# A change to a kernel

A Trainium2 kernel in raw Bass. Each change is traced through the code before it is run; then its result is given, and at the end why.

## The inputs

The reference program's inputs, by name, type and shape:

~~~text
x: float32 [256, 512]
src: int32 [4352]
dst: int32 [4352]
edge_weight: float32 [4352]
L0_gnn_W: float32 [512, 512]
L0_gnn_b: float32 [512]
L0_mix_W_qkv: float32 [512, 1536]
L0_mix_random_matrix: float32 [64, 32]
L0_mix_W_out: float32 [512, 512]
L0_mix_b_out: float32 [512]
L0_ffn_Wg: float32 [512, 8]
L0_ffn_bg: float32 [8]
L0_ffn_W1: float32 [8, 512, 64]
L0_ffn_b1: float32 [8, 64]
L0_ffn_W2: float32 [8, 64, 512]
L0_ffn_b2: float32 [8, 512]
L1_gnn_weight: float32 [512, 512]
L1_gnn_bias: float32 [512]
L1_mix_w_qkv: float32 [1536, 512]
L1_mix_b_qkv: float32 [1536]
L1_mix_w_proj: float32 [512, 512]
L1_mix_b_proj: float32 [512]
L1_mix_w_feat: float32 [256, 512]
L1_ffn_ln1_g: float32 [512]
L1_ffn_ln1_b: float32 [512]
L1_ffn_Wr: float32 [512, 64]
L1_ffn_codebook: float32 [64, 64]
L1_ffn_W1: float32 [64, 512, 64]
L1_ffn_b1: float32 [64, 64]
L1_ffn_W2: float32 [64, 64, 512]
L1_ffn_b2: float32 [64, 512]
L1_ffn_Ws1: float32 [512, 1024]
L1_ffn_bs1: float32 [1024]
L1_ffn_Ws2: float32 [1024, 512]
L1_ffn_bs2: float32 [512]
L1_ffn_ffln_g: float32 [512]
L1_ffn_ffln_b: float32 [512]
L1_ffn_Wf1: float32 [512, 64]
L1_ffn_bf1: float32 [64]
L1_ffn_Wf2: float32 [64, 512]
L1_ffn_bf2: float32 [512]
~~~

## The kernel

This version passes the check below. Parts that the changes do not touch are left out, as marked.

~~~python
from contextlib import ExitStack
import numpy as np
import concourse.bass as bass
from concourse import mybir
ALU = mybir.AluOpType
ACT = mybir.ActivationFunctionType
F32 = mybir.dt.float32
F32R = mybir.dt.float32r
F16 = mybir.dt.float16
I32 = mybir.dt.int32
U32 = mybir.dt.uint32
P = 128
T = 256
D = 512
NT = T // P
KT = D // P
# ... lines 17 to 42 left out
SLOTS = 4
# ... lines 44 to 59 left out
assert SLOTS == BODY and RAWS == BODY
# ... lines 61 to 93 left out
SERIES = {
    "b2_hi": B2, "b2_lo": B2, "shares_hi": SHARES, "shares_lo": SHARES, "fs": SECOND,
    "sq": SECOND, "sum": SECOND, "norm": PAIR, "nb": PAIR, "min": ELU, "exp": ELU,
    "bn": LN, "mv": LN, "var": LN, "rstd": LN, "xn": NORMS,
# ... lines 98 to 111 left out
    before = 0
# ... lines 113 to 117 left out
def nth(name, n):
    return series(name)[1] + n
# ... lines 120 to 125 left out
def gnn_kernel(nc, x, edges, stream, cols, small, bg, rows0, rows1, codebook, b2_0, b2_1, wf2, out):
    with ExitStack() as ctx:
# ... lines 128 to 130 left out
        def sem(name):
            name = series(name)[0]
            if name not in sems:
                sems[name] = ctx.enter_context(nc.semaphore(name))
            return sems[name]
        bank = [ctx.enter_context(nc.psum_tensor(f"bank{i}", [P, 512], F32)) for i in range(8)]
        raw = sb("raw", [P, RAWS, 2048])
        w_hi = [sb(f"w_hi{i}", [P, 2048], F32R) for i in range(SLOTS)]
        w_lo = [sb(f"w_lo{i}", [P, 2048], F32R) for i in range(SLOTS)]
# ... lines 140 to 142 left out
        base = sb("base", [P, NT, D])
        xn = sb("xn", [P, NT, D])
# ... lines 145 to 150 left out
        wide_hi = sb("wide_hi", [P, 2048], F32R)
        wide_lo = sb("wide_lo", [P, 2048], F32R)
        pick = wide_hi[0:64, 1536:1536 + 2 * P].rearrange("p (n t) -> p n t", n=2)
# ... lines 154 to 199 left out
        b2_hi, b2_rest = kf_hi[:, 0:D], kf_lo[0:REST_ROW2 + 1, 0:D]
        cT_hi, cT_again = qf_hi[:, 0:T], qf_lo[0:REST_ROW2 + 1, 0:T]
# ... lines 202 to 210 left out
        spare = SLOTS - 1
        hots = (adj_hi[:, :, :].rearrange("p a b -> p (a b)"), adj_lo[:, :, :].rearrange("p a b -> p (a b)"),
                st_hi[:, 0:4 * T], st_lo[:, 0:4 * T], w_hi[spare][:, 0:4 * T], w_hi[spare][:, 4 * T:8 * T],
                w_lo[spare][:, 0:4 * T], w_lo[spare][:, 4 * T:8 * T])
# ... lines 215 to 223 left out
        def values(t, tt, at=0, to=D // 2):
# ... lines 225 to 282 left out
        def _(pool):
# ... lines 284 to 287 left out
            pool.affine_select(out=ident[:, :], in_=ident[:, :], compare_op=ALU.not_equal, fill=1.0, base=0,
# ... lines 289 to 302 left out
            def base1():
                pool.wait_ge(sem("rows1_in"), 16)
                for n, row in enumerate((ROW_GNN1, ROW_PROJ1)):
                    for tt in range(NT):
# ... lines 307 to 310 left out
                        pool.tensor_tensor(base[:, tt, :], (base if n else xs)[:, tt, :], rows[:, row, :],
                                           ALU.add).then_inc(sem("base1"), 1)
# ... lines 313 to 331 left out
        def _(pe):
            def mm3(o, a_hi, a_lo, b_hi, b_lo, first, last):
                pe.matmul(o, a_hi, b_hi, start=first, stop=False)
                pe.matmul(o, a_hi, b_lo, start=False, stop=False)
                return pe.matmul(o, a_lo, b_hi, start=False, stop=last)
# ... lines 337 to 352 left out
            def token_parts(t_hi, t_lo, i, tt):
                return [(t_hi[:, kt * T + tt * P:kt * T + (tt + 1) * P], t_lo[:, kt * T + tt * P:kt * T + (tt + 1) * P],
                         w_hi[i % SLOTS][:, kt * D:(kt + 1) * D], w_lo[i % SLOTS][:, kt * D:(kt + 1) * D])
# ... lines 356 to 359 left out
            def turn(tag, tt, halved=False):
                pe.wait_ge(sem(f"{tag}_xn"), nth(f"{tag}_xn", tt + 1))
                for kt in range(KT):
                    b = bank[(4 if halved and kt >= KT // 2 else 6) + tt]
                    ins = pe.transpose(b[:, kt * P:(kt + 1) * P], xn[:, tt, kt * P:(kt + 1) * P], ident[:, :])
                ins.then_inc(sem(f"{tag}_turned"), 1)
            def tokens_out(tag, banks, i, tt, kts=range(KT)):
                weights_ready(pe, i)
                for kt in kts:
                    a = slice(kt * T + tt * P, kt * T + (tt + 1) * P)
                    b = slice(kt * D, (kt + 1) * D)
                    ins = mm3(bank[banks[tt]][:, :], xT_hi[:, a], xT_lo[:, a], w_hi[i % SLOTS][:, b],
                              w_lo[i % SLOTS][:, b], kt == 0, kt == KT - 1)
# ... lines 373 to 395 left out
            def query(m):
                pe.wait_ge(sem("ln0_lo"), nth("ln0_lo", 2))
                pe.wait_ge(sem("fold_lo"), nth("fold_lo", 2))
                for kt in range(KT):
                    a = slice(kt * 512 + m * P, kt * 512 + (m + 1) * P)
                    b = slice(kt * T, (kt + 1) * T)
                    ins = mm3(bank[2][:, m * T:(m + 1) * T], wide_hi[:, a], wide_lo[:, a], xT_hi[:, b], xT_lo[:, b],
# ... lines 403 to 405 left out
            def key(tt):
                pe.wait_ge(sem("fold_lo"), nth("fold_lo", 4))
                for kt in range(KT):
                    a = slice(kt * T + tt * P, kt * T + (tt + 1) * P)
                    b = slice(kt * 512 + T, kt * 512 + 2 * T)
                    ins = mm3(bank[3][:, tt * T:(tt + 1) * T], xT_hi[:, a], xT_lo[:, a], wide_hi[:, b],
                              wide_lo[:, b], kt == 0, kt == KT - 1)
                if tt == 1:
                    ins.then_inc(sem("k_done"), 1)
            def key_values(m):
# ... lines 416 to 418 left out
                for tt in range(NT):
                    a = slice(tt * T + m * P, tt * T + (m + 1) * P)
                    b = slice((2 * tt + m) * VW, (2 * tt + m + 1) * VW)
                    ins = mm3(bank[2 + m][:, 0:VW], kf_hi[:, a], kf_lo[:, a], v_hi[:, b], v_lo[:, b],
# ... lines 423 to 446 left out
            def aggregate(tag, part, tt, hs=(0, 1)):
                for h in hs:
                    a = slice(part * T + tt * P, part * T + (tt + 1) * P)
                    b = slice(h * D, (h + 1) * D)
                    ins = mm3(bank[tt][:, :], adj_hi[:, h, a], adj_lo[:, h, a], pr_hi[:, b], pr_lo[:, b],
# ... lines 452 to 455 left out
            for tt in range(NT):
                for m in range(2):
                    a = slice(m * T + tt * P, m * T + (tt + 1) * P)
                    b = slice(m * ZW, (m + 1) * ZW)
                    ins = mm3(z_banks[tt][m][:, 0:ZW], qf_hi[:, a], qf_lo[:, a], wide_hi[:, b], wide_lo[:, b], True, True)
# ... lines 461 to 473 left out
            def row_sum(b, n):
                pe.wait_ge(sem("picks"), 4)
                pe.matmul(b[:, :], pick[0:STACK, n, :], wide_hi[0:STACK, 1024:1024 + D], start=True, stop=False)
# ... lines 477 to 486 left out
            turn("ln1", 0)
            after_low(bank[3][:, :], mixes[1], "a", "z_lo", 2).then_inc(sem("ob_done"), 1)
            def spread(tag, g, n, lap=None):
                if g:
                    pe.wait_ge(sem(f"{tag}_act_lo"), at(nth(f"{tag}_act_lo", 2 * g - 2), lap, BODY))
                pe.wait_ge(sem("comb1_16"), 1)
                units = sel[:, n * P:(n + 1) * P] if lap is None else sel[:, bass.ds(lap * (2 * P) + n * P, P)]
                pe.matmul(bank[6 + g % 2][:, 0:T], units, combT16[:, :], start=True, stop=True)\
                  .then_inc(sem(f"{tag}_spread"), 1)
            def up_part(tag, i, g, j, mm):
                for kt in range(KT):
                    a = slice(kt * D + (2 * j + mm) * P, kt * D + (2 * j + mm + 1) * P)
                    b = slice(kt * T, (kt + 1) * T)
                    ins = mm3(bank[2 + j][:, mm * T:(mm + 1) * T], w_hi[i % SLOTS][:, a],
                              w_lo[i % SLOTS][:, a], xT_hi[:, b], xT_lo[:, b], kt == 0, kt == KT - 1)
                if mm == 1:
                    ins.then_inc(sem(f"{tag}_up"), 1)
            def up_half(tag, i, g, j, lap=None):
                weights_ready(pe, i, lap)
                if g:
                    pe.wait_ge(sem(f"{tag}_act"), at(nth(f"{tag}_act", 4 * g - 2 + 2 * j), lap, 2 * BODY))
                for mm in range(2):
                    up_part(tag, i, g, j, mm)
            def up(tag, i, routed, g, lap=None):
                for j in range(2):
                    up_half(tag, i, g, j, lap)
                    if routed and j == 0:
                        spread(tag, g, g - SHARED_GROUPS, lap)
            def down_part(i, g, tt, m, first, last=False):
                a = slice((g % 2) * 1024 + m * T + tt * P, (g % 2) * 1024 + m * T + (tt + 1) * P)
                b = slice(m * D, (m + 1) * D)
                return mm3(bank[tt][:, :], wide_hi[:, a], wide_lo[:, a], w_hi[i % SLOTS][:, b],
                           w_lo[i % SLOTS][:, b], first and m == 0, last)
            def down_half(tag, i, g, j, lap=None):
                pe.wait_ge(sem(f"{tag}_act_lo"), at(nth(f"{tag}_act_lo", 2 * g + j + 1), lap, BODY))
                for m in (2 * j, 2 * j + 1):
                    for tt in range(NT):
                        ins = down_part(i, g, tt, m, g == 0)
                ins.then_inc(sem(f"{tag}_down"), 1)
            def down(tag, i, g, lap=None):
# ... lines 527 to 534 stand in the diff
                    ins = pe.transpose(b[:, kt * P:(kt + 1) * P], xn[:, tt, kt * P:(kt + 1) * P], ident[:, :])
                    if kt == KT - 1 or tt and kt == KT // 2 - 1:
                        ins.then_inc(sem("sums_turned"), 1)
            def last_down(tag, i, g):
                weights_ready(pe, i)
# ... lines 540 to 560 stand in the diff
                for kt in range(KT):
                    a = slice(kt * T + tt * P, kt * T + (tt + 1) * P)
                    b = slice(SM_WG + kt * E0, SM_WG + (kt + 1) * E0)
                    ins = pe.matmul(bank[(4, 1)[tt]][:, 8:16], fb[:, a], smr[:, b], start=(kt == 0),
                                    stop=(kt == KT - 1))
                ins.then_inc(sem("lg0_done"), 1)
            pe.wait_ge(sem("x1"), 1)
            row_sum(bank[2], 1)
            logits0(0)
            weights_ready(pe, UP0)
            units = [token_parts(xT_hi, xT_lo, UP0, tt) for tt in range(NT)]
            pe.wait_ge(sem("ln1_hi"), nth("ln1_hi", 1))
            early(bank[2][:, :], units[0], "a", False)
            turn("ln1", 1)
            after_low(bank[2][:, :], units[0], "a", "ln1_lo", 1).then_inc(sem("ffn0_up"), 1)
            def turn_shares(tt):
                pe.wait_ge(sem("comb0"), tt + 1)
                pe.transpose(bank[(5, 4)[tt]][0:96, 0:P], comb[:, tt, 0:96], ident[:, :])\
                  .then_inc(sem("comb0_turned"), 1)
            pe.wait_ge(sem("x1"), 2)
            row_sum(bank[3], 1)
            logits0(1)
            pe.wait_ge(sem("ln1_hi"), nth("ln1_hi", 2))
            early(bank[3][:, :], units[1], "a", False)
            turn_shares(0)
            turn("h0", 0)
            after_low(bank[3][:, :], units[1], "a", "ln1_lo", 2).then_inc(sem("ffn0_up"), 1)
            turn_shares(1)
            def expert_bias(tt):
                a = slice(tt * P, (tt + 1) * P)
                pe.wait_ge(sem("b2_0_lo"), 1)
                pe.wait_ge(sem("shares0_lo"), tt + 1)
                pe.matmul(bank[tt][:, :], cT_hi[0:96, a], b2a[:, :], start=True, stop=False)
            weights_ready(pe, DOWN0)
            units = [[(wide_hi[:, m * T + tt * P:m * T + (tt + 1) * P], wide_lo[:, m * T + tt * P:m * T + (tt + 1) * P],
                       w_hi[DOWN0 % SLOTS][:, m * D:(m + 1) * D], w_lo[DOWN0 % SLOTS][:, m * D:(m + 1) * D])
                      for m in range(KT)] for tt in range(NT)]
            expert_bias(0)
            pe.wait_ge(sem("h0_hi"), nth("h0_hi", 1))
# ... lines 600 to 625 left out
            def turned_out(tag, banks, i):
                weights_ready(pe, i)
                for m in range(KT):
                    for kt in range(KT):
                        a = slice(kt * D + m * P, kt * D + (m + 1) * P)
                        b = slice(kt * T, (kt + 1) * T)
                        ins = mm3(bank[banks[m // 2]][:, (m % 2) * T:(m % 2 + 1) * T], w_hi[i % SLOTS][:, a],
                                  w_lo[i % SLOTS][:, a], xT_hi[:, b], xT_lo[:, b], kt == 0, kt == KT - 1)
# ... lines 634 to 637 left out
            def features(n, name, b):
                pe.wait_ge(sem(f"{name}_lo"), nth(f"{name}_lo", 2))
                for tt in range(NT):
                    for kt in range(KT):
                        a = slice(n * 1024 + kt * T + tt * P, n * 1024 + kt * T + (tt + 1) * P)
                        f = slice(ST_FEAT + kt * M1, ST_FEAT + (kt + 1) * M1)
                        ins = mm3(bank[b][:, tt * M1:(tt + 1) * M1], wide_hi[:, a], wide_lo[:, a], st_hi[:, f],
# ... lines 645 to 654 left out
            norms("k1", flat(xn), 0)
# ... lines 656 to 672 left out
            for m in range(2):
# ... lines 674 to 680 left out
                for tt in range(NT):
                    a = slice(tt * M1 + m * P, tt * M1 + (m + 1) * P)
                    b = slice(tt * D, (tt + 1) * D)
                    ins = mm3(bank[(6, 2)[m]][:, :], kf_hi[:, a], kf_lo[:, a], v_hi[:, b], v_lo[:, b], tt == 0,
# ... lines 685 to 689 left out
            for kt in range(KT):
                for m in range(2):
                    a = slice(m * D + kt * P, m * D + (kt + 1) * P)
                    b = slice(m * T, (m + 1) * T)
                    ins = mm3(bank[4 + kt // 2][:, (kt % 2) * T:(kt % 2 + 1) * T], xT_hi[:, a], xT_lo[:, a],
# ... lines 695 to 740 left out
            for j in range(2):
                for mm in range(2):
                    for tt in range(NT):
                        a = slice((2 * j + mm) * P, (2 * j + mm + 1) * P)
                        ins = pe.transpose(bank[6 + j][:, mm * T + tt * P:mm * T + (tt + 1) * P], xn[:, tt, a],
                                           ident[:, :])
                ins.then_inc(sem("ffn1_up"), 1)
            up_part("ffn1", FFN1 + 1, 1, 0, 1)
            for mm in range(2):
                up_part("ffn1", FFN1 + 1, 1, 1, mm)
            weights_ready(pe, FFN1 + 2)
            pe.wait_ge(sem("wf1_centred"), 1)
            for j in range(2):
                down_half("ffn1", FFN1 + 2, 0, j)
                if j == 0:
                    for tt in range(NT):
                        pe.wait_ge(sem("comb1"), tt + 1)
                        ins = pe.transpose(bank[4][:, tt * P:(tt + 1) * P], comb[:, tt, :], ident[:, :])
                    ins.then_inc(sem("comb1_turned"), 1)
            with pe.Fori(0, LAPS) as lap:
                for n in range(STEADY, STEADY + BODY):
                    kind, g = FFN1_ORDER[n]
                    if kind == "up":
                        up("ffn1", FFN1 + n, True, g, lap)
                    else:
                        down("ffn1", FFN1 + n, g, lap)
            last_down("ffn1", BLOCKS - 1, GROUPS - 1)
            def f1(tt, kts):
                for kt in kts:
                    if tt == 0:
                        pe.wait_ge(sem("sums_act"), 1)
                        pe.wait_ge(sem("sums_dve"), 1)
                    else:
                        pe.wait_ge(sem("sums_act"), 2 + kt // 2)
                    ins = pe.matmul(bank[2 + tt][0:64, 0:P], wf1s[:, kt, :],
                                    fa[:, kt * T + tt * P:kt * T + (tt + 1) * P], start=(kt == 0), stop=(kt == KT - 1))
                if kt == KT - 1:
                    ins.then_inc(sem("f1_done"), 1)
            def scales(tt):
                pe.wait_ge(sem("ln5_rstd"), nth("ln5_rstd", tt + 1))
                pe.matmul(bank[6 + tt][0:64, T:T + P], rstd[:, tt:tt + 1].to_broadcast([P, 64]), ident[:, :], start=True,
                          stop=True).then_inc(sem("f1_scales"), 1)
            def f2(b, tt, c0, c1):
                pe.wait_ge(sem("f1_silu"), tt + 1)
# ... lines 785 to 793 stand in the diff
            pe.wait_ge(sem("f2_ones"), 1)
            f2(4, 0, *halves_of[0])
            f2(6, 0, *halves_of[1])
            f2(5, 1, *halves_of[0])
            f2(7, 1, *halves_of[1])
        @block.scalar
        def _(act):
            act.dma_start(edge_i[:, 0:2, :], edges[:, 0:2, :]).then_inc(sem("ends_in"), 16)
            act.wait_ge(sem("mhalf_made"), 1)
            act.activation(warm[:, :], mhalf[:, :], ACT.Exp)
            def high_block(i, lap=None):
                r = raw_index(i)
                act.wait_ge(sem(f"raw_in{r % RAWS}"), at(raw_count(r), lap, 16))
                if i >= SLOTS:
                    event, n = last_use(i - SLOTS)
                    act.wait_ge(sem(event), at(nth(event, n), lap, BODY))
                act.activation(w_hi[i % SLOTS][:, :], raw[:, r % RAWS, :], ACT.Copy).then_inc(sem("hi_cut"), 1)
            def high_static():
                r = RAW_STATIC
                act.wait_ge(sem(f"raw_in{r % RAWS}"), nth(f"raw_in{r % RAWS}", 16 * (r // RAWS + 1)))
                act.activation(st_hi[:, :], raw[:, r % RAWS, 0:STATIC], ACT.Copy).then_inc(sem("static_hi_cut"), 1)
            def high(tag, o, i, wait, n, scale=1.0):
                act.wait_ge(sem(wait), nth(wait, n))
                act.activation(o, i, ACT.Copy, scale=scale).then_inc(sem(f"{tag}_hi"), 1)
            def high_turned(tag, o, tt):
                high(tag, tile_of(o, tt), tile_of_bank(6 + tt), f"{tag}_turned", tt + 1)
            def affine_ln4(tt, kts, o, event):
                for kt in kts:
                    b = bank[(6 if kt < KT // 2 else 4) + tt]
                    act.activation(o[:, kt * T + tt * P:kt * T + (tt + 1) * P], b[:, kt * P:(kt + 1) * P], ACT.Identity,
                                   scale=colsb[:, COL_LN_G + kt:COL_LN_G + kt + 1],
                                   bias=colsb[:, COL_LN_B + kt:COL_LN_B + kt + 1]).then_inc(sem(event), 1)
            def copy_units(tt):
                act.wait_ge(sem("units0"), tt + 1)
                act.activation(xn[:, tt, :], bank[2 + tt][:, :], ACT.Copy)\
                   .then_inc(sem("units0_full"), 1)
            def high_fold(n, h):
                high("fold", folded(wide_hi, n, h), bank[2 + 2 * n + h][:, :].rearrange("p (m c) -> p m c", m=2),
                     "fold_done", 2 * n + h + 1)
# ... lines 833 to 836 left out
            act.activation(ew_hi[:, :], ewf, ACT.Copy).then_inc(sem("ew_cut"), 1)
            act.wait_ge(sem("ew_cut"), 1)
            for j in range(ET):
                act.wait_ge(sem("hot_src"), j + 1)
                hot = hots[j % HOTS]
                ins = act.activation(hot[:, 2 * T:3 * T], f32(hot[:, T:2 * T]), ACT.Copy, scale=f32(ew_hi[:, j:j + 1]))
                if j in ACT_LO:
                    act.wait_ge(sem("ew_cut"), 2)
                    ins = act.activation(hot[:, 3 * T:4 * T], f32(hot[:, T:2 * T]), ACT.Copy, scale=ew_lo[:, j:j + 1])
# ... lines 846 to 857 left out
                if j == 22:
                    elu_exp("k", fb[:, 512:1024], xn[:, 0, :])
                if j == 23:
                    high("k", kf_hi[:, :], xn[:, 1, :], "k_f", 1)
# ... lines 862 to 864 left out
                if j == 30:
                    high("rows", wide_hi[0:STACK, 1024:1024 + D], rows[0:STACK, ROW_V1, :], "rows0_in", 16)
# ... lines 867 to 872 left out
            high("kv", wide_hi[:, 0:2 * ZW], fb[:, 0:2 * ZW], "ksums", 2)
# ... lines 874 to 879 left out
            for tt in range(NT):
                act.wait_ge(sem("ln1_turned"), nth("ln1_turned", tt + 1))
                act.activation(tile_of(fb, tt), tile_of_bank(6 + tt), ACT.Copy).then_inc(sem("ln1_full"), 1)
# ... lines 883 to 889 left out
            def hidden(tag, func, g, col, lap=None):
                for j in range(2):
                    act.wait_ge(sem(f"{tag}_up"), at(nth(f"{tag}_up", 2 * g + j + 1), lap, BODY))
                    if g:
                        act.wait_ge(sem(f"{tag}_act_lo"), at(nth(f"{tag}_act_lo", 2 * g - 1 + j), lap, BODY))
# ... lines 895 to 900 left out
            for tt in range(NT):
                high("shares0", cT_hi[0:96, tt * P:(tt + 1) * P], bank[(5, 4)[tt]][0:96, 0:P], "comb0_turned", tt + 1)
                high_turned("h0", wide_hi, tt)
# ... lines 904 to 912 left out
            for name, n, f, sq in (("k1", 0, fa, flat(xn)), ("q1", 1, fb, fa)):
# ... lines 914 to 918 left out
                for h in range(2):
                    a = slice(h * 512, (h + 1) * 512)
                    high(name, wide_hi[:, n * 1024 + h * 512:n * 1024 + (h + 1) * 512], f[:, a],
# ... lines 922 to 936 left out
            for tt in range(NT):
                high("v1", v_hi[:, tt * D:(tt + 1) * D], xn[:, tt, :], "v1_f", tt + 1)
# ... lines 939 to 947 left out
            for h in range(2):
                high("y1", v_hi[:, h * 512:(h + 1) * 512], bank[4 + h][:, :], "y1_turned", h + 1)
            for tt in range(NT):
                act.wait_ge(sem("ln4_turned"), nth("ln4_turned", tt + 1))
                affine_ln4(tt, range(KT // 2 if tt else 0, KT), xT_hi, "ln4_hi_act")
                affine_ln4(tt, range(KT // 2, KT), fb, "ln4_full_act")
            copy_units(0)
            act.wait_ge(sem("r_done"), nth("r_done", 1))
            act.activation(rT[:, :], bank[4][0:64, 0:T], ACT.Copy).then_inc(sem("rT"), 1)
            for tt in range(NT):
                act.wait_ge(sem("shift"), tt + 1)
                act.activation(base[:, tt, :], xs[:, tt, :], ACT.Identity, scale=gain[:, tt:tt + 1],
                               bias=shift[:, tt:tt + 1]).then_inc(sem("base2"), 1)
            copy_units(1)
            for tt in range(NT):
                act.wait_ge(sem("negmax1"), nth("negmax1", tt + 1))
                act.activation(wk[:, tt, 2:4], top[:, tt, 0:2], ACT.Exp, bias=wk[:, tt, 0:1],
                               accum_out=wk[:, tt, 1:2]).then_inc(sem("sum1"), 1)
            def ffn1_step(n, lap=None, cut=True):
                kind, g = FFN1_ORDER[n]
                if kind == "up":
                    hidden("ffn1", ACT.Silu, g, COL_B1, lap)
                if n == 0:
                    high_block(FFN1 + SLOTS - 1)
                if cut:
                    high_block(FFN1 + n + SLOTS, lap)
            for n in range(STEADY):
                ffn1_step(n)
            with act.Fori(0, LAPS - 1) as lap:
                for n in range(STEADY, STEADY + BODY):
                    ffn1_step(n, lap)
            for n in range(STEADY + (LAPS - 1) * BODY, len(FFN1_ORDER)):
                ffn1_step(n, None, FFN1 + n + SLOTS < BLOCKS)
                if n == STEADY + (LAPS - 1) * BODY:
                    act.wait_ge(sem("comb1_16"), 1)
                    act.activation(cT_again[0:E1, :], bank[4][0:E1, 0:T], ACT.Copy)
                    high("shares1", cT_hi[:, :], bank[4][:, 0:T], "comb1_16", 1)
                    act.wait_ge(sem("b2_1_in"), 16)
                    act.activation(b2_rest[E1:REST_ROW2 + 1, :], b2s[E1:REST_ROW2 + 1, 1, :], ACT.Copy)
# ... lines 987 to 994 stand in the diff
                               bank[(6, 4)[h] + tt][:, 2 * h * P:2 * (h + 1) * P].rearrange("p (k t) -> p k t", k=2),
                               ACT.Copy).then_inc(sem("sums_act"), 1)
            def copy_f1(tt):
                act.wait_ge(sem("f1_done"), tt + 1)
                act.activation(rows[0:64, 1, tt * P:(tt + 1) * P], bank[2 + tt][0:64, 0:P], ACT.Copy)\
                   .then_inc(sem("f1_copied"), 1)
            def silu(tt):
                act.wait_ge(sem("f1_scaled"), tt + 1)
                act.wait_ge(sem("f1_bias"), 1)
# ... lines 1004 to 1014 stand in the diff
        @block.vector
        def _(dve):
# ... lines 1017 to 1022 stand in the diff
                dve.wait_ge(sem(f"{tag}_bn"), nth(f"{tag}_bn", tt + 1))
                dve.bn_aggr(mv[:, tt, :], st[:, tt, 0:6 * n_parts]).then_inc(sem(f"{tag}_mv"), 1)
                dve.wait_ge(sem(f"{tag}_mv"), nth(f"{tag}_mv", tt + 1))
                if tag == "ln3":
                    dve.tensor_scalar(ve2[:, tt:tt + 1], mv[:, tt, 1:2], 1.0 + LN_EPS, LN_EPS * LN_EPS, ALU.mult,
                                      ALU.add).then_inc(sem("normed_var"), 1)
                dve.tensor_scalar(ve[:, tt:tt + 1], mv[:, tt, 1:2], LN_EPS, None, ALU.add)\
                   .then_inc(sem(f"{tag}_var"), 1)
            def normalize(tag, tile, tt, out):
                dve.wait_ge(sem(f"{tag}_rstd"), nth(f"{tag}_rstd", tt + 1))
                dve.tensor_scalar(out, tile, mv[:, tt, 0:1], rstd[:, tt:tt + 1], ALU.subtract,
                                  ALU.mult).then_inc(sem(f"{tag}_xn"), 1)
            def low(tag, o, i, hi, n=1):
                dve.wait_ge(sem(f"{tag}_hi"), nth(f"{tag}_hi", n))
                dve.tensor_tensor(o, i, f32(hi), ALU.subtract).then_inc(sem(f"{tag}_lo"), 1)
            def low_turned(tag, lo, hi, tt):
                low(tag, tile_of(lo, tt), tile_of_bank(6 + tt), tile_of(hi, tt), tt + 1)
            def low_block(i, lap=None):
                dve.wait_ge(sem("hi_cut"), at(i + 1, lap, BODY))
                dve.tensor_tensor(w_lo[i % SLOTS][:, :], raw[:, raw_index(i) % RAWS, :],
                                  f32(w_hi[i % SLOTS][:, :]), ALU.subtract).then_inc(sem("raw_used"), 1)
            def low_half(i, h):
                a = slice(h * 1024, (h + 1) * 1024)
                dve.wait_ge(sem("hi_cut"), i + 1)
                ins = dve.tensor_tensor(w_lo[i % SLOTS][:, a], raw[:, raw_index(i) % RAWS, a],
                                        f32(w_hi[i % SLOTS][:, a]), ALU.subtract)
                if h:
                    ins.then_inc(sem("raw_used"), 1)
            def low_static():
                dve.wait_ge(sem("static_hi_cut"), 1)
                dve.tensor_tensor(st_lo[:, :], raw[:, RAW_STATIC % RAWS, 0:STATIC], f32(st_hi[:, :]),
                                  ALU.subtract).then_inc(sem("raw_used"), 1)
            x_tiles = [xs[:, tt, :] for tt in range(NT)]
            xn_tiles = [xn[:, tt, :] for tt in range(NT)]
            fa_tiles = [fa[:, tt * D:(tt + 1) * D] for tt in range(NT)]
            dve.memset(ones32[:, :], 1.0).then_inc(sem("ones32_made"), 1)
            dve.wait_ge(sem("ones32_made"), 1)
            dve.tensor_copy(ones[:, :], ones32[:, 0:1].to_broadcast([P, P])).then_inc(sem("ones_made"), 1)
            def set_columns():
# ... lines 1062 to 1089 left out
            def low_fold(n, h):
                low("fold", folded(wide_lo, n, h), bank[2 + 2 * n + h][:, :].rearrange("p (m c) -> p m c", m=2),
                    folded(wide_hi, n, h), 2 * n + h + 1)
            for j in range(ET):
# ... lines 1094 to 1107 left out
                if j == 26:
                    dve.wait_ge(sem("pidx_made"), 1)
                    for a in (0, REST_ROW):
                        dve.tensor_scalar(pcol[a:a + 32, 4:5], pcol[a:a + 32, 0:1], -float(a), None,
                                          ALU.add).then_inc(sem("picks"), 1)
# ... lines 1113 to 1129 left out
                if j == 21:
                    dve.wait_ge(sem("q_exp"), 1)
                    dve.scalar_tensor_tensor(out=fb[:, 0:512], in0=bank[2][:, :], scalar=0.0, in1=fa[:, 512:1024],
                                             op0=ALU.max, op1=ALU.add).then_inc(sem("q_f"), 1)
# ... lines 1134 to 1137 left out
                if j == 23:
                    dve.wait_ge(sem("k_exp"), nth("k_exp", 1))
                    dve.scalar_tensor_tensor(out=xn[:, 1, :], in0=bank[3][:, :], scalar=0.0, in1=xn[:, 0, :],
                                             op0=ALU.max, op1=ALU.add).then_inc(sem("k_f"), 1)
                if j == 24:
                    low("k", kf_lo[:, :], xn[:, 1, :], kf_hi[:, :])
# ... lines 1144 to 1160 left out
            low("kv", wide_lo[:, 0:2 * ZW], fb[:, 0:2 * ZW], wide_hi[:, 0:2 * ZW])
            low("rows", wide_hi[REST_ROW:STACK, 1024:1024 + D], rows[REST_ROW:STACK, ROW_V1, :],
                wide_hi[REST_ROW:STACK, 1024:1024 + D])
            low("pr_b", pr_lo[:, D:2 * D], bank[7][:, :], pr_hi[:, D:2 * D])
            for tt in range(NT):
# ... lines 1166 to 1168 left out
                for m in range(2):
                    dve.tensor_scalar(nrm[:, tt, 4 * m:4 * m + 4], z_banks[tt][m][:, 256:ZW], NORM_EPS, None,
                                      ALU.add).then_inc(sem("nrm"), 1)
# ... lines 1172 to 1176 left out
                for m in range(2):
                    ins = dve.tensor_tensor(xn[:, tt, m * 256:(m + 1) * 256].rearrange("p (h f) -> p h f", h=4),
# ... lines 1179 to 1187 left out
            def mixed0(tt):
                event = ("agg0_done", "agg0b_done")[tt]
                dve.wait_ge(sem(event), nth(event, 1))
                dve.scalar_tensor_tensor(out=base[:, tt, :], in0=bank[tt][:, :], scalar=degr[:, tt:tt + 1],
                                         in1=xs[:, tt, :], op0=ALU.mult, op1=ALU.add).then_inc(sem("mixed0"), 1)
# ... lines 1193 to 1197 left out
            for tt in range(NT):
# ... lines 1199 to 1201 left out
                dve.tensor_tensor(xs[:, tt, :], bank[2 + tt][:, :], base[:, tt, :], ALU.add).then_inc(sem("x1"), 1)
# ... lines 1203 to 1229 left out
            def gate_pick(tt):
                dve.wait_ge(sem("lg0_done"), nth("lg0_done", tt + 1))
                dve.tensor_tensor(lg[:, tt, 0:E0], bank[(4, 1)[tt]][:, 8:16], bgs[:, :],
                                  ALU.add).then_inc(sem("lg0"), 1)
# ... lines 1234 to 1244 left out
            def gated_units(tt):
# ... lines 1246 to 1248 left out
                dve.scalar_tensor_tensor(out=xn[:, tt, :].rearrange("p (e c) -> p e c", e=E0),
# ... lines 1250 to 1263 left out
            low_turned("h0", wide_lo, wide_hi, 0)
            gated_units(1)
            low_shares0(1)
            def hidden(tag, g, routed, lap=None):
                for j in range(2):
# ... lines 1269 to 1271 left out
                    if g:
                        dve.wait_ge(sem(f"{tag}_act_lo"), at(nth(f"{tag}_act_lo", 2 * g - 1 + j), lap, BODY))
# ... lines 1274 to 1281 left out
                    else:
                        dve.tensor_scalar(wide_hi[:, o], fa[:, a], SHARED_SCALE, None, ALU.mult)\
                           .then_inc(sem(f"{tag}_act_hi"), 1)
                        dve.wait_ge(sem(f"{tag}_act_hi"), nth(f"{tag}_act_hi", 2 * g + j + 1))
                        dve.scalar_tensor_tensor(out=wide_lo[:, o], in0=fa[:, a], scalar=SHARED_SCALE,
                                                 in1=f32(wide_hi[:, o]), op0=ALU.mult, op1=ALU.subtract)\
                           .then_inc(sem(f"{tag}_act_lo"), 1)
# ... lines 1289 to 1291 left out
                    dve.tensor_copy(wide_hi[:, o], fb[:, a]).then_inc(sem(f"{tag}_act_hi"), 1)
                    dve.wait_ge(sem(f"{tag}_act_hi"), at(nth(f"{tag}_act_hi", 2 * g + j + 1), lap, BODY))
                    dve.tensor_tensor(wide_lo[:, o], fb[:, a], f32(wide_hi[:, o]), ALU.subtract)\
                       .then_inc(sem(f"{tag}_act_lo"), 1)
            low_block(5)
            for tt in range(NT):
                dve.wait_ge(sem("ffn0_out"), tt + 1)
                dve.tensor_tensor(xs[:, tt, :], bank[tt][:, :], xs[:, tt, :], ALU.add).then_inc(sem("x2"), 1)
                stats("ln2", x_tiles[tt], tt, "x2", tt + 1)
                if tt == 0:
                    low_turned("h0", wide_lo, wide_hi, 1)
# ... lines 1303 to 1314 left out
            dve.tensor_tensor(colsb[0:64, COL_BF1:COL_BF1 + 1], colsb[0:64, COL_BF1:COL_BF1 + 1], bank[4][0:64, 0:1],
                              ALU.add).then_inc(sem("f1_bias"), 1)
# ... lines 1317 to 1325 left out
            def expert_rows():
                dve.wait_ge(sem("pidx_made"), 1)
                dve.tensor_copy(pcol[0:64, 2:3], pcol[0:64, 0:1])
                dve.tensor_scalar(pcol[64:P, 2:3], pcol[64:P, 0:1], -64.0, None, ALU.add).then_inc(sem("pmod"), 1)
# ... lines 1330 to 1333 left out
            for name, n, f, sq, col in (("k1", 0, fa, flat(xn), COL_BK), ("q1", 1, fb, fa, COL_BQ)):
                dve.wait_ge(sem(f"{name}_done"), nth(f"{name}_done", 1))
                for m in range(2):
                    dve.tensor_scalar(f[:, m * T:(m + 1) * T], bank[2 + 2 * n][:, m * T:(m + 1) * T],
                                      colsb[:, col + m:col + m + 1], None, ALU.add).then_inc(sem(f"{name}_f"), 1)
                if n == 0:
                    expert_rows()
                for h in range(2):
                    a = slice(h * 512, (h + 1) * 512)
                    o = slice(n * 1024 + h * 512, n * 1024 + (h + 1) * 512)
                    low(name, wide_lo[:, o], f[:, a], wide_hi[:, o], h + 1)
                dve.wait_ge(sem(f"{name}_sq"), nth(f"{name}_sq", 2))
                dve.tensor_tensor(sq[:, 0:512], sq[:, 0:512], sq[:, 512:1024], ALU.add).then_inc(sem(f"{name}_sum"), 1)
                dve.wait_ge(sem(f"{name}_sum"), nth(f"{name}_sum", 1))
                dve.tensor_tensor(sq[:, 0:T], sq[:, 0:T], sq[:, T:2 * T], ALU.add).then_inc(sem(f"{name}_sum"), 1)
# ... lines 1349 to 1358 left out
            for tt in range(NT):
                dve.wait_ge(sem("v1_done"), nth("v1_done", tt + 1))
                dve.tensor_tensor(xn[:, tt, :], bank[4 + tt][:, :], rows[:, ROW_V1, :], ALU.add)\
                   .then_inc(sem("v1_f"), 1)
            for tt in range(NT):
                a = slice(tt * D, (tt + 1) * D)
                low("v1", v_lo[:, a], xn[:, tt, :], v_hi[:, a], tt + 1)
            negative_norms(1, "q1")
            low_block(9)
            def denominator(tt):
# ... lines 1369 to 1371 left out
                dve.tensor_tensor_reduce(q, q, bank[7][:, 0:M1], M1 ** -0.5, DENOM_EPS, ALU.mult, ALU.add,
# ... lines 1373 to 1375 left out
            def mixed1(tt):
                dve.wait_ge(sem("agg1_done"), nth("agg1_done", tt + 1))
                dve.wait_ge(sem("base1"), 4)
                dve.tensor_tensor(base[:, tt, :], bank[tt][:, :], base[:, tt, :], ALU.add).then_inc(sem("mixed1"), 1)
# ... lines 1380 to 1392 left out
            def affine_ln4(tt, o, event):
                for kt in range(KT // 2):
                    dve.tensor_scalar(o[:, kt * T + tt * P:kt * T + (tt + 1) * P],
                                      bank[6 + tt][:, kt * P:(kt + 1) * P], colsb[:, COL_LN_G + kt:COL_LN_G + kt + 1],
                                      colsb[:, COL_LN_B + kt:COL_LN_B + kt + 1], ALU.mult, ALU.add)\
# ... lines 1398 to 1405 left out
            for tt in range(NT):
# ... lines 1407 to 1409 left out
                dve.scalar_tensor_tensor(out=xs[:, tt, :], in0=bank[2 + tt][:, :], scalar=degr[:, tt:tt + 1],
                                         in1=base[:, tt, :], op0=ALU.mult, op1=ALU.add).then_inc(sem("x3"), 1)
# ... lines 1412 to 1418 left out
                dve.tensor_scalar(xn[:, tt, :], xs[:, tt, :], mv[:, tt, 0:1], rstd2[:, tt:tt + 1], ALU.subtract,
# ... lines 1420 to 1425 left out
            for tt in range(NT):
                dve.wait_ge(sem("ln3_rstd"), nth("ln3_rstd", tt + 1))
                dve.tensor_scalar(gain[:, tt:tt + 1], rstd[:, tt:tt + 1], 1.0, None, ALU.add)
# ... lines 1429 to 1432 left out
            dve.scalar_tensor_tensor(out=wf1s[:, :, :], in0=bank[0][:, 0:64].unsqueeze(1).to_broadcast([P, KT, 64]),
                                     scalar=-1.0 / D, in1=wf1s[:, :, :], op0=ALU.mult, op1=ALU.add)\
# ... lines 1435 to 1442 left out
            def ffn1_step(n, lap=None, cut=True):
# ... lines 1444 to 1446 left out
                if cut:
                    low_block(FFN1 + n + SLOTS, lap)
            low_block(12)
            hidden("ffn1", 0, False)
            for tt in range(NT):
                dve.wait_ge(sem("sum1"), nth("sum1", tt + 1))
                dve.reciprocal(wk[:, tt, 4:5], wk[:, tt, 1:2]).then_inc(sem("score1"), 1)
                dve.wait_ge(sem("score1"), nth("score1", tt + 1))
                dve.tensor_scalar(wk[:, tt, 5:7], wk[:, tt, 2:4], wk[:, tt, 4:5], None, ALU.mult)\
                   .then_inc(sem("weights1"), 1)
                dve.wait_ge(sem("weights1"), tt + 1)
                dve.wait_ge(sem("topf1"), nth("topf1", tt + 1))
                for k, c in enumerate((comb, comb2)):
                    dve.tensor_scalar(c[:, tt, :], iota2[:, :], topf[:, tt, k:k + 1], wk[:, tt, 5 + k:6 + k],
                                      ALU.is_equal, ALU.mult).then_inc(sem("picked"), 1)
                dve.wait_ge(sem("picked"), 2 * tt + 2)
                dve.tensor_tensor(comb[:, tt, :], comb[:, tt, :], comb2[:, tt, :], ALU.add).then_inc(sem("comb1"), 1)
            low_block(13)
            spread_halves(1, bank[4])
            hidden("ffn1", 1, False)
            for n in range(STEADY):
                low_block(FFN1 + n + SLOTS)
            with dve.Fori(0, LAPS - 1) as lap:
                for n in range(STEADY, STEADY + BODY):
                    ffn1_step(n, lap)
            for n in range(STEADY + (LAPS - 1) * BODY, len(FFN1_ORDER)):
                ffn1_step(n, None, FFN1 + n + SLOTS < BLOCKS)
                if n == STEADY + (LAPS - 1) * BODY:
                    low("shares1", cT_hi[E1:P, :], bank[4][E1:P, 0:T], cT_hi[E1:P, :])
                    dve.wait_ge(sem("b2_1_hi"), nth("b2_1_hi", 1))
                    dve.tensor_tensor(b2_rest[REST_ROW2:REST_ROW2 + 1, :], b2s[REST_ROW2:REST_ROW2 + 1, 1, :],
                                      f32(b2_rest[REST_ROW2:REST_ROW2 + 1, :]), ALU.subtract)
                    low("b2_1", b2_rest[0:E1, :], b2s[0:E1, 0, :], b2_hi[0:E1, :])
                    dve.tensor_scalar(cT_again[E1:REST_ROW2, :], ones32[E1:REST_ROW2, 0:1].to_broadcast([32, T]), 0.0, None,
                                      ALU.mult).then_inc(sem("shared_row"), 1)
                    dve.wait_ge(sem("shared_row"), 1)
                    for a in (E1, REST_ROW2):
                        dve.tensor_scalar(cT_again[a:a + 1, :], ones32[a:a + 1, 0:1].to_broadcast([1, T]), SHARED_SCALE, None,
                                          ALU.mult).then_inc(sem("shared_row"), 1)
            def copy_turned(tt):
                dve.wait_ge(sem("sums_turned"), tt + 1)
                dve.tensor_copy(fa[:, 2 * T:4 * T].rearrange("p (k t) -> p k t", k=2)[:, :, tt * P:(tt + 1) * P],
                                bank[4 + tt][:, 2 * P:4 * P].rearrange("p (k t) -> p k t", k=2))\
                   .then_inc(sem("sums_dve"), 1)
            def scaled(tt):
                dve.wait_ge(sem("f1_copied"), tt + 1)
# ... lines 1493 to 1513 stand in the diff
    return m.reshape(KT, P, -1).transpose(1, 0, 2).reshape(P, -1)
def interleaved(m):
    e, h, c = m.shape
    return m.reshape(e, h // UNITS, UNITS, c).transpose(1, 0, 2, 3).reshape(e * h, c)
def kernel(**inputs):
    import concourse.bacc as bacc
    from concourse.bass_utils import run_bass_kernel_spmd
    w = {k: np.asarray(v) for k, v in inputs.items()}
    qkv0, qkv1 = w["L0_mix_W_qkv"], w["L1_mix_w_qkv"]
    blocks = [
        qkv0[:, 0:D].T, qkv0[:, D:2 * D].T, qkv0[:, 2 * D:], w["L0_gnn_W"].T, w["L0_mix_W_out"],
        w["L0_ffn_W1"].transpose(1, 0, 2).reshape(D, E0 * DFF), w["L0_ffn_W2"].reshape(E0 * DFF, D), w["L1_gnn_weight"],
        qkv1[0:D].T, qkv1[D:2 * D].T, qkv1[2 * D:].T, w["L1_mix_w_proj"].T,
    ]
    ws1, ws2, w1, w2 = w["L1_ffn_Ws1"], w["L1_ffn_Ws2"], w["L1_ffn_W1"], w["L1_ffn_W2"]
    for kind, g in FFN1_ORDER:
        if g < SHARED_GROUPS:
            blocks.append(ws1[:, g * D:(g + 1) * D] if kind == "up" else ws2[g * D:(g + 1) * D])
        else:
            e = slice((g - SHARED_GROUPS) * D // DFF, (g - SHARED_GROUPS + 1) * D // DFF)
            blocks.append(interleaved(w1[e].transpose(0, 2, 1)).T if kind == "up" else interleaved(w2[e]))
    static = np.zeros((P, 2048), np.float32)
    static[:, ST_FEAT:ST_RF] = blocks_of(w["L1_mix_w_feat"].T)
    static[:, ST_RF:ST_F] = blocks_of(w["L1_ffn_Wr"])
    static[:, ST_F:ST_F + KT * 64] = blocks_of(w["L1_ffn_Wf1"])
    packed = [blocks_of(b) for b in blocks]
    for n in range(UNSPLIT):
        packed[n] = packed[n].reshape(P, KT, KT, P).transpose(0, 2, 1, 3).reshape(P, -1)
    packed.insert(RAW_STATIC, static)
    cols = np.zeros((P, COLS), np.float32)
    rows0, b2_0 = np.zeros((STACK, D), np.float32), np.zeros((96, D), np.float32)
    for a in (0, REST_ROW):
        rows0[a], rows0[a + 1], rows0[a + UNIT_ROW] = w["L0_gnn_b"], w["L0_mix_b_out"], w["L0_ffn_b1"].reshape(E0 * DFF)
    for a in (0, 32, 64):
        b2_0[a:a + E0] = w["L0_ffn_b2"]
    b2_1 = np.zeros((P, 2, D), np.float32)
    for a in (0, E1):
        b2_1[a:a + E1, 0] = w["L1_ffn_b2"]
    b2_1[E1, 1] = b2_1[REST_ROW2, 1] = w["L1_ffn_bs2"]
# ... lines 1553 to 1580 left out
~~~

## The check

Each version is built for the chip and then run in the instruction-level simulator with its race detector on. The run must end, and the outputs must be finite and agree with the reference within bounds. A version can fail by a data race, a semaphore race, a deadlock, NaN or inf, wrong values, a read of memory that it has not written, or a refusal by the build. The simulator fills memory that was never written with NaN and refuses most reads of bytes that still belong to an earlier tile.

## Change 1, to the kernel above

~~~diff
--- before.py
+++ after.py
@@ -527,8 +527,8 @@
                 weights_ready(pe, i, lap)
                 for j in range(2):
                     down_half(tag, i, g, j, lap)
-            def turn_sums(tt):
-                for kt in range(KT):
+            def turn_sums(tt, kts):
+                for kt in kts:
                     if kt == 0 or tt and kt == KT // 2:
                         pe.wait_ge(sem("sums"), tt + 1 + kt // 2)
                     b = bank[(6 if kt < KT // 2 else 4) + tt]
@@ -540,21 +540,27 @@
                 pe.wait_ge(sem("b2_1_lo"), nth("b2_1_lo", 1))
                 pe.wait_ge(sem("shares1_lo"), nth("shares1_lo", 1))
                 pe.wait_ge(sem("shared_row"), 3)
-                def biases(tt):
+                def biases(tt, last=False):
                     a = slice(tt * P, (tt + 1) * P)
                     pe.matmul(bank[tt][:, :], cT_hi[:, a], b2_hi[:, :], start=False, stop=False)
-                    pe.matmul(bank[tt][:, :], cT_again[:, a], b2_rest[:, :], start=False, stop=False)
+                    return pe.matmul(bank[tt][:, :], cT_again[:, a], b2_rest[:, :], start=False, stop=last)
+                def second_tile(o, c0, c1, opens):
+                    for m in range(KT):
+                        a = slice((g % 2) * 1024 + m * T + P, (g % 2) * 1024 + m * T + 2 * P)
+                        b = slice(m * D + c0, m * D + c1)
+                        ins = mm3(o, wide_hi[:, a], wide_lo[:, a], w_hi[i % SLOTS][:, b], w_lo[i % SLOTS][:, b],
+                                  opens and m == 0, opens and m == KT - 1)
+                    return ins
                 biases(0)
-                for tt in range(NT):
-                    for m in range(KT):
-                        if tt == 1 and m == KT // 2:
-                            turn_sums(0)
-                        if tt == 0 and m % 2 == 0:
-                            pe.wait_ge(sem(f"{tag}_act_lo"), nth(f"{tag}_act_lo", 2 * g + m // 2 + 1))
-                        ins = down_part(i, g, tt, m, False, m == KT - 1)
-                    ins.then_inc(sem(f"{tag}_out"), 1)
-                    if tt == 0:
-                        biases(1)
+                for m in range(KT):
+                    if m % 2 == 0:
+                        pe.wait_ge(sem(f"{tag}_act_lo"), nth(f"{tag}_act_lo", 2 * g + m // 2 + 1))
+                    ins = down_part(i, g, 0, m, False, m == KT - 1)
+                ins.then_inc(sem(f"{tag}_out"), 1)
+                second_tile(bank[1][:, 0:D // 2], 0, D // 2, False)
+                biases(1, True).then_inc(sem(f"{tag}_out"), 1)
+                turn_sums(0, range(KT))
+                second_tile(bank[5][:, 0:D // 2], D // 2, D, True).then_inc(sem(f"{tag}_out"), 1)
             pe.wait_ge(sem("mixed0"), NT)
             def logits0(tt):
                 pe.wait_ge(sem("ln1_full"), tt + 1)
@@ -785,9 +791,11 @@
                 pe.matmul(bank[b][:, 0:c1 - c0], fb[:, tt * P:(tt + 1) * P], wf2s[:, c0:c1], start=True,
                           stop=True).then_inc(sem("f2_done"), 1)
             halves_of = ((0, D // 2), (D // 2, D))
-            f1(0, range(KT))
-            turn_sums(1)
+            turn_sums(1, range(KT // 2))
+            f1(0, range(KT // 2))
             scales(0)
+            turn_sums(1, range(KT // 2, KT))
+            f1(0, range(KT // 2, KT))
             f1(1, range(KT))
             scales(1)
             pe.wait_ge(sem("wf2_in"), 32)
@@ -987,8 +995,7 @@
                     high("b2_1", b2_hi[:, :], b2s[:, 0, :], "b2_1_in", 16)
             def copy_sums(tt):
                 act.wait_ge(sem("ffn1_out"), tt + 1)
-                for a in (slice(0, D // 2), slice(D // 2, D)) if tt else (slice(0, D),):
-                    act.activation(xn[:, tt, a], bank[tt][:, a], ACT.Copy).then_inc(sem("sums"), 1)
+                act.activation(xn[:, tt, :], bank[tt][:, :], ACT.Copy).then_inc(sem("sums"), 1)
             def copy_turned(tt, h):
                 act.wait_ge(sem("sums_turned"), tt + 1 + (h if tt else 0))
                 act.activation(fa[:, 2 * h * T:2 * (h + 1) * T].rearrange("p (k t) -> p k t", k=2)[:, :, tt * P:(tt + 1) * P],
@@ -1004,11 +1011,11 @@
                 act.activation(fb[0:64, tt * P:(tt + 1) * P], rows[0:64, 0, tt * P:(tt + 1) * P], ACT.Silu,
                                bias=colsb[0:64, COL_BF1:COL_BF1 + 1]).then_inc(sem("f1_silu"), 1)
             copy_sums(0)
+            copy_sums(1)
             copy_turned(0, 0)
-            copy_sums(1)
-            copy_f1(0)
             copy_turned(1, 0)
             copy_turned(1, 1)
+            copy_f1(0)
             silu(0)
             copy_f1(1)
             silu(1)
@@ -1017,6 +1024,9 @@
             def stats(tag, tile, tt, event, n, parts=((0, D),)):
                 n_parts = len(parts)
                 for h, (c0, c1) in enumerate(parts):
+                    if h:
+                        residual(1, 0, D // 2)
+                        last_sums()
                     dve.wait_ge(sem(event), nth(event, n + h))
                     ins = dve.bn_stats(st[:, tt, 6 * h:6 * h + 6], tile[:, c0:c1])
                 ins.then_inc(sem(f"{tag}_bn"), 1)
@@ -1493,21 +1503,27 @@
                 dve.wait_ge(sem("f1_scales"), tt + 1)
                 dve.tensor_tensor(rows[0:64, 0, tt * P:(tt + 1) * P], bank[6 + tt][0:64, T:T + P],
                                   rows[0:64, 1, tt * P:(tt + 1) * P], ALU.mult).then_inc(sem("f1_scaled"), 1)
-            def residual(tt):
+            def residual(tt, c0, c1):
                 dve.wait_ge(sem("base2"), 2)
-                dve.tensor_tensor(base[:, tt, :], base[:, tt, :], xn[:, tt, :], ALU.add).then_inc(sem("base3"), 1)
+                dve.tensor_tensor(base[:, tt, c0:c1], base[:, tt, c0:c1], xn[:, tt, c0:c1], ALU.add)\
+                   .then_inc(sem("base3"), 1)
+            def last_sums():
+                dve.wait_ge(sem("sums"), 2)
+                dve.wait_ge(sem("ffn1_out"), 3)
+                dve.tensor_tensor(xn[:, 1, D // 2:D], bank[5][:, 0:D // 2], xn[:, 1, D // 2:D],
+                                  ALU.add).then_inc(sem("sums"), 1)
             stats("ln5", xn_tiles[0], 0, "sums", 1)
-            residual(0)
+            residual(0, 0, D)
             copy_turned(0)
             stats("ln5", xn_tiles[1], 1, "sums", 2, ((0, D // 2), (D // 2, D)))
             scaled(0)
             dve.wait_ge(sem("ln5_rstd"), nth("ln5_rstd", 2))
-            residual(1)
+            residual(1, D // 2, D)
             scaled(1)
             for n, (b, tt, c0, c1) in enumerate(((4, 0, 0, D // 2), (6, 0, D // 2, D), (5, 1, 0, D // 2),
                                                  (7, 1, D // 2, D))):
                 dve.wait_ge(sem("f2_done"), n + 1)
-                dve.wait_ge(sem("base3"), tt + 1)
+                dve.wait_ge(sem("base3"), n if tt else 1)
                 dve.tensor_tensor(xs[:, tt, c0:c1], bank[b][:, 0:c1 - c0], base[:, tt, c0:c1],
                                   ALU.add).then_inc(sem("y_done"), 1)
 def blocks_of(m):
~~~

### Trace

1. The hunks in order.
- `turn_sums` takes `kts`; banks 6/7 for kt 0-1, banks 4/5 for kt 2-3; semaphores `sums`, `sums_turned`.
- `last_down`: tile 1 is split by columns. Columns 0:256 accumulate in bank 1, while the last group's columns 256:512 go to bank 5, columns 0:256. `biases(1)` moves after the first part. `ffn1_out` gets 3 increments instead of 2.
- PE tail: `turn_sums(1)` and `f1(0)` are each cut in two around `scales(0)`.
- ACT: `copy_sums(1)` becomes one copy with one increment, and `copy_f1(0)` moves later.
- DVE: `stats` calls `residual(1, 0, D // 2)` and `last_sums()` before its second part. `residual` takes columns, `last_sums` is new, and the `base3` waits change.

2. Arithmetic of tile 1. Bank 1 already holds the earlier groups over all 512 columns. `second_tile(bank[1][:, 0:D // 2], 0, D // 2, False)` adds m = 0..3 with no start. `a` runs from (g%2)*1024 + m*256 + 128 for 128 columns, which is what `down_part` has at tt=1; `b` is m*512 to m*512+256. `biases(1, True)` then adds both bias products on all 512 columns and closes with stop. The other call takes `b` from m*512+256 to (m+1)*512, starts at m=0 and stops at m=3 in bank 5. Bank 1's right half plus bank 5 is the full sum, with no bias counted twice.

3. Could the start in bank 5 clear another group's bits? The Trainium skill's PSUM page puts the zero region at one bank on the written quadrants, so bank 1 keeps its bits. No other PE write goes to bank 5 before the read: `turn_sums(0, ...)` uses 6 and 4, `turn_sums(1, range(KT // 2))` uses 7, `f1` uses 2, `scales(0)` uses 6.

4. Is bank 5 free at `second_tile`? Its last printed readers are the ACT `affine_ln4` copies for tile 1, whose results feed FFN1. PE later uses `xT_hi` through all the groups, and the ACT queue has long moved past those reads: the final `act_lo` waits depend on later ACT work. The region is old by a whole FFN.

5. Values of `ffn1_out`: 1 after tile 0, 2 at the last bias of tile 1, 3 after bank 5. All come from PE. ACT waits for 1 and 2, and DVE's `last_sums` for 3. When ACT reads the whole of bank 1 at value 2, does PE still write it? After `biases(1, True)` no line writes bank 1. This holds for its unfinished right half too, whose missing group is in bank 5.

6. Values of `sums`: ACT gives 1 and 2, DVE gives 3. Could DVE's increment satisfy someone's wait for 2? `last_sums` first executes `dve.wait_ge(sem("sums"), 2)`, so the third cannot overtake. PE waits: `turn_sums(0)` for 1; kt=0 of tile 1 for 1+1+0=2; kt=2 for 1+1+1=3. The transposes of xn[:,1,256:512] hence see the completed sum, and those at kt 0-1 read only columns 0:256, disjoint from DVE's rewrite.

7. Bank 5 again: DVE reads columns 0:256 after `ffn1_out` 3. PE's next writes are the transposes into columns 256:512 of the same bank, a collision if they overlapped. They stand behind `sums` 3, which is the increment on that very DVE read. Closed. ACT `copy_turned(1, 1)` reads bank 5 behind `sums_turned` 3, and `f2(5, ...)` follows `f1(1)`, which waits for `sums_act` 3.

8. `sums_turned`: tile 0 increments at kt=3 only, giving 1. Tile 1 gives 2 at kt=1 and 3 at kt=3. ACT waits are 1, 2, 3 for (0,0), (1,0), (1,1), on banks 6, 7, 5. DVE's `copy_turned(0)` waits for 1 and reads bank 4.

9. `f1(0, range(KT // 2))` starts bank 2 at kt=0 after `sums_act` 1 and `sums_dve` 1. Does the break lose the accumulation? The instructions between write banks 6 and 5 only. `f1(0, range(KT // 2, KT))` has start False, stops at kt=3, and the test `kt == KT - 1` increments `f1_done` once. The first call ends with kt=1 and does not increment.

10. `scales(0)` writes bank 6, columns 256:384. ACT's read of bank 6 ended by `sums_act` 1. `scales(1)` writes bank 7 after `f1(1)` saw `sums_act` 3, while the read of bank 7 is number 2. `f2(6, ...)` and `f2(7, ...)` wait on `f1_silu`, which follows DVE's `f1_scaled` reads.

11. Deadlock question.
- PE: bank 5 product, `sums` 2 (ACT, needs out 2), `sums_act` 1 (ACT after `copy_sums(1)`), `sums_dve` 1, `ln5_rstd` 1, `sums` 3.
- DVE: `stats` tile 0, residual, `copy_turned(0)`, first half of tile 1, `last_sums` needing `ffn1_out` 3, which PE issued before any wait on DVE's later work.
- ACT: both copies, the three turned copies (the last needs PE's kt=3), then `copy_f1(0)` on `f1_done` 1.
- DVE `scaled(0)` needs `f1_copied` 1 and `f1_scales` 1, both reachable. ACT `silu(0)` needs `f1_scaled` 1, then `copy_f1(1)`, then DVE `scaled(1)`.
No cycle appears. The producer of `ln5_rstd` is in left-out lines; no printed ACT line of this tail makes it, and tile 0's value needs only tile 0's statistics.

12. DVE data order. In `stats` for tile 1, h=0 waits for `sums` 2 and reads columns 0:256. At h=1, `residual(1, 0, D // 2)` reads the same half. `last_sums` writes xn[:,1,256:512] in place from bank 5 plus xn: one PSUM input and one SBUF input, legal on VectorE. The second `bn_stats` waits for `nth("sums", 3)`, DVE's own completion, so the skill's warning on same-engine read-after-write is met. `residual(1, D // 2, D)` follows that wait.

13. `base3`: 1 for tile 0, 2 for tile 1 left, 3 for tile 1 right. The final loop waits 1, 1, 2, 3 for n = 0..3; n=2 reads the left columns and n=3 the right. Each matches.

14. Are `residual` and `last_sums` defined when `stats` reaches them? Python resolves them at the call. Both precede the only printed call with two parts, and the other printed calls use the default single part, so h stays 0. The left-out `stats` calls cannot be checked.

15. Weighing: the riskiest access is bank 5, shared by a PE product, a DVE read and the later PE transposes. `dve.wait_ge(sem("ffn1_out"), 3)` and the PE wait for `sums` 3 close it on both sides. No fault was met in values, counts or order, so the version is expected to pass.

Verdict before the run: it passes the check (chance of passing: 88 in 100).

### Result

The version passed the check.

## Why change 1 passed

A near version failed with a data race:

~~~text
PsumBankConflict: PSUM bank conflict (core 0): PE WRITE(bank6) and the earlier Activation READ(bank6) both use PSUM bank 6, partitions 0-31, and nothing orders them: the earlier instruction is Activation instruction #202 and engine PE is only synchronized with Activation instructions through #201.
Prior Instruction I-2039 : ACT Activation wait:S[sums_turned]>=1 out=[dt.float32@fa_set:[[1024, 128], [256, 2], [1, 128]]] in=[dt.float32@bank6_set:[[512, 128], [1, 256]], 0, 1, 0] func=ActivationFunctionType.Copy  update:S[sums_act]++1
[cut]
~~~

From that version to this one:

~~~diff
--- before.py
+++ after.py
@@ -793,6 +793,6 @@
             halves_of = ((0, D // 2), (D // 2, D))
             turn_sums(1, range(KT // 2))
+            f1(0, range(KT // 2))
             scales(0)
-            f1(0, range(KT // 2))
             turn_sums(1, range(KT // 2, KT))
             f1(0, range(KT // 2, KT))
~~~

The easiest place to break is bank 6 in the PE tail. `scales(0)` writes `bank[6 + tt][0:64, T:T + P]`, columns 256 to 383. ACT's `copy_turned(0, 0)` reads columns 0 to 255 of the same bank. Disjoint columns do not help: the Trainium skill's PSUM page guards PSUM by bank and 32-partition quadrant.

In `scales`, the only wait is `pe.wait_ge(sem("ln5_rstd"), nth("ln5_rstd", tt + 1))`, which says nothing about ACT's copy. What orders the two is `pe.wait_ge(sem("sums_act"), 1)` inside `f1(0, range(KT // 2))`, issued on PE just before `scales(0)`. The copy itself makes that increment.

The near version differs only in calling `scales(0)` before that `f1`. Its message shows the prior instruction, Activation #202, waiting for `S[sums_turned]>=1`, reading 256 columns of bank 6 and updating `sums_act`: `copy_turned(0, 0)`. PE was synchronized only through #201, likely `copy_sums(1)`, via the `sums` wait for 2. The PE write is not named; it is likely the `scales(0)` matmul.

Bank 5 is held by `dve.wait_ge(sem("ffn1_out"), 3)` before DVE's read, and by PE's wait for `sums` 3 before its next transposes there.

The trace in hindsight. The forecast was right. Steps 9 and 10 decided it: step 9 places `f1(0, range(KT // 2))` behind `sums_act` 1, and step 10 uses that count to end ACT's read of bank 6 before `scales(0)`. Step 10 does not quote the wait or say that it stands in `f1` rather than in `scales`. Step 15 chose bank 5 as the riskiest access, while the near run broke on bank 6. Step 4 relied partly on left-out lines for the age of bank 5, step 11 for the producer of `ln5_rstd`, and step 14 for other `stats` calls. For the simulator, the pass settles these doubts; no chip run is shown.

To carry over. When PE calls are reordered or split, list which earlier call carried the wait that frees each PSUM bank, and check that it still precedes every write to that bank, even one at disjoint columns.
